# A change to a kernel

A Trainium2 kernel in raw Bass. Each change is traced through the code before it is run; then its result is given, and at the end why.

## The inputs

The reference program's inputs, by name, type and shape:

~~~text
x: float32 [12500, 128]
src: int32 [400000]
dst: int32 [400000]
edge_attr_64: float32 [400000, 64]
L0_gnn_node_W1: float32 [128, 64]
L0_gnn_node_b1: float32 [64]
L0_gnn_node_W2: float32 [64, 64]
L0_gnn_node_b2: float32 [64]
L0_gnn_edge_W1: float32 [64, 64]
L0_gnn_edge_b1: float32 [64]
L0_gnn_edge_W2: float32 [64, 64]
L0_gnn_edge_b2: float32 [64]
L0_gnn_msg_W1: float32 [192, 64]
L0_gnn_msg_b1: float32 [64]
L0_gnn_msg_W2: float32 [64, 64]
L0_gnn_msg_b2: float32 [64]
L0_gnn_upd_W1: float32 [192, 64]
L0_gnn_upd_b1: float32 [64]
L0_gnn_upd_W2: float32 [64, 128]
L0_gnn_upd_b2: float32 [128]
L0_gnn_ln_g: float32 [128]
L0_gnn_ln_b: float32 [128]
~~~

## The kernel

This version passes the check below. Parts that the changes do not touch are left out, as marked.

~~~python
import numpy as np
import concourse.bass as bass
import concourse.mybir as mybir
from contextlib import ExitStack
F32, I32 = mybir.dt.float32, mybir.dt.int32
ALU, ACT, AX = mybir.AluOpType, mybir.ActivationFunctionType, mybir.AxisListType
ds = bass.ds
P = 128
H = 64
D = 128
W = 64
TILES = 5
UE = TILES * P
HALF = UE // 2
ROUND = 25
CHUNKS = [5, 4, 4, 4, 4, 4]
SLOT_AT = [0, 5]
RING = 5
HOTS = 3
BRING = 9
BLAG = BRING - 1
LEAD = 5
GN = 500
GJ = 4
# ... lines 25 to 30 stand in the diff
def build(nc, a, out):
    with ExitStack() as stack:
        program(nc, a, out, stack)
def program(nc, a, out, stack):
    def sb(name, shape, dt):
        return stack.enter_context(nc.sbuf_tensor(name, shape, dt))
    def ps(name, shape, dt=F32):
        return stack.enter_context(nc.psum_tensor(name, shape, dt))
    def sem(name):
        return stack.enter_context(nc.semaphore(name))
    N = a["x"].shape[0]
    E = a["edgeT"].shape[1]
    UNITS = E // UE
    GROUPS = N // GN
    ROUNDS = UNITS // ROUND
    WINDOWS = -(-N // W)
    NPAD = N + W
    assert UNITS * UE == E and ROUNDS * ROUND == UNITS and GROUPS * GN == N and ROUNDS == GROUPS
    assert sum(CHUNKS) == ROUND and LEAD + max(AT.values()) < ROUND
    PAIRS = -(-N // (2 * NB))
    whole = N // (2 * NB)
    left = N - whole * 2 * NB
    assert PAIRS == whole + 1 and 0 < left <= NB and left % GJ == 0
    pair_of = [(k * 2 * NB, 2, NB) for k in range(whole)] + [(whole * 2 * NB, 1, left)]
    a_table = nc.dram_tensor("a_table", (NPAD, H), F32, kind="Internal").ap()
# ... lines 56 to 64 stand in the diff
    w_e1 = sb("w_e1", [P, P], F32)
    b_e1 = sb("b_e1", [P, 1], F32)
    w_n1 = sb("w_n1", [D, H], F32)
    b_n1 = sb("b_n1", [P, 1], F32)
    n2T = sb("n2T", [H, H], F32)
    e2T = sb("e2T", [H, H], F32)
    m2T = sb("m2T", [H, H], F32)
    wm1 = sb("wm1", [H, 3, H], F32)
    u1g = sb("u1g", [H, H], F32)
    vecs = sb("vecs", [H, 3], F32)
    b_m1 = sb("b_m1", [1, H], F32)
    ones = sb("ones", [P, P], F32)
    w_ab = sb("w_ab", [P, 2 * H], F32)
    b_ab = sb("b_ab", [P, 2, H], F32)
    w_ux = sb("w_ux", [D, H], F32)
    w_ug = sb("w_ug", [H + 1, H], F32)
    b_u1 = sb("b_u1", [H, 1], F32)
    w_u2 = sb("w_u2", [H + 1, D], F32)
# ... lines 83 to 94 stand in the diff
    SR = 3
    xT = [work[:, k * 2 * NB:(k + 1) * 2 * NB] for k in range(XR)]
# ... lines 97 to 105 stand in the diff
    dst_raw = sb("dst_raw", [P, TILES], I32)
    src_raw = sb("src_raw", [P, TILES], I32)
    dst_f = sb("dst_f", [P, TILES], F32)
    a_rows = sb("a_rows", [P, TILES, H], F32)
    iota_k = sb("iota_k", [P, W], F32)
    def piece_of_work(k, rows, shape=None):
        t = work[0:rows, k * BANK:(k + 1) * BANK]
# ... lines 113 to 123 stand in the diff
    rstd = sb("rstd", [GP, GJ], F32)
    var = sb("var", [GP, GJ], F32)
    half = sb("half", [GP, GJ], F32)
    bits = sb("bits", [GP, GJ], I32)
    p_hid = ps("p_hid", [P, 2, BANK])
# ... lines 129 to 135 stand in the diff
    p_w, p_a, p_u, p_flag = p_last[:, 0:2 * H], p_last[:, 2 * H:3 * H], p_last[0:H + 1, 3 * H:5 * H], p_last[0:1, 400:401]
    spans = [(k, min(BANK, UNITS - k), bank) for k, bank in zip(range(0, UNITS, BANK), (p_const, p_last))]
    assert spans[-1][0] + spans[-1][1] == UNITS
    CUT = BANK // 4
    pieces = [(k + at, min(CUT, c - at), at, bank) for k, c, bank in spans for at in range(0, c, CUT)]
    ends = sb("ends", [P, 2, len(pieces)], F32)
    s_wx = sem("x_layer_in")
    s_bx = sem("x_bias_in")
    s_wf = sem("first_fold_in")
    s_w = sem("weights_in")
    s_bias = sem("biases_in")
    s_dst = sem("dst_in")
    s_src = sem("src_in")
    s_x = [sem(f"x_in{i}") for i in range(XR)]
    s_const = sem("constants")
    s_pool = sem("pool_constants")
    s_fold = sem("folded")
    s_fcopy = sem("folded_copied")
    s_h = sem("hidden_psum")
    s_n1 = sem("hidden_done")
    s_ab = sem("ab_psum")
    s_abc = sem("ab_copied")
    s_sta = [sem(f"a_stored{i}") for i in range(SR)]
    s_stb = [sem(f"b_stored{i}") for i in range(SR)]
    s_pad = sem("pad_stored")
    s_sf = sem("start_float")
    s_ends = sem("piece_ends")
    s_local = sem("local_dst")
    s_sp = sem("start_spread")
    s_v = sem("vector_chain")
    s_bad = sem("bad_sum")
    s_flag = sem("flag_done")
    e_in = [sem(f"e_in{i}") for i in range(2)]
# ... lines 169 to 179 stand in the diff
    marks = {str(e.engine): sem(f"mark{n}") for n, e in enumerate((nc.sync, nc.gpsimd, nc.tensor, nc.scalar, nc.vector))}
    gen = {n: sem("gen_" + n) for n in ("in", "b", "hid_mm", "hid", "pre_mm", "pre", "msg", "hot", "sum", "done", "v")}
    bias_loads = [(vecs[:, 0:1], a["node_b2"].unsqueeze(1)), (vecs[:, 1:2], a["edge_b2"].unsqueeze(1)),
                  (b_m1[:, :], a["msg_b1"].unsqueeze(0))]
# ... lines 184 to 189 stand in the diff
        (w_e1[0:H, 0:H], a["edge_W1"]), (w_e1[H:P, H:P], a["edge_W1"]),
        (b_e1[0:H, :], a["edge_b1"].unsqueeze(1)), (b_e1[H:P, :], a["edge_b1"].unsqueeze(1)),
        (w_ux[:, :], a["upd_W1"][0:D, :]), (b_u1[:, :], a["upd_b1"].unsqueeze(1)),
        (w_u2[0:H, :], a["upd_W2"]), (w_u2[H:H + 1, :], a["upd_b2"].unsqueeze(0)),
        (ln_g[:, :], a["ln_g"].partition_broadcast(P)), (ln_b[:, :], a["ln_b"].partition_broadcast(P)),
    ]
    s_w2 = sem("later_weights_in")
    s_ux = sem("up_x_in")
    s_um = sem("up_mean")
    s_uu = sem("up_hidden_psum")
    s_uh = sem("up_hidden")
    s_ud = sem("up_psum")
    s_uv = sem("up_vector_chain")
    s_uo = sem("up_result")
    s_out = sem("out_stored")
    def stores(k, which):
        return len([n for n in range(k) if n % SR == which])
    def table_rows(table, k):
        first, gs, n = pair_of[k]
        return table[first:first + gs * n, :].rearrange("(g p j) n -> p g (j n)", g=gs, j=GJ)
    def staged(k, which):
        _, gs, n = pair_of[k]
        return to_ab[0:n // GJ, k % SR, which, 0:gs * GJ, :].rearrange("p (g j) n -> p g (j n)", j=GJ)
    def sync_nodes(eng):
        LAG = 3
        eng.dma_start(w_n1[:, :], a["node_W1"]).then_inc(s_wx, 16)
        for k in range(PAIRS + LAG):
            if k < PAIRS:
                first, gs, n = pair_of[k]
                if k >= XR:
                    eng.wait_ge(s_h, k - XR + 1)
                eng.dma_start(xT[k % XR][:, 0:gs * n], a["xT"][:, first:first + gs * n]).then_inc(s_x[k % XR], 16)
            if k == 0:
                for rows in (slice(0, H), slice(H, P)):
                    eng.dma_start(b_n1[rows, :], a["node_b1"].unsqueeze(1)).then_inc(s_bx, 16)
            if k == 1:
                for to, of in bias_loads:
                    eng.dma_start(to, of).then_inc(s_bias, 16)
            if k == 4:
                eng.dma_start(src[:, 0:FIRST], a["src"][:, 0:FIRST]).then_inc(s_src, 16)
# ... lines 230 to 233 left out
        eng.dma_start(src[:, FIRST:], a["src"][:, FIRST:]).then_inc(s_src, 16)
    def a_table_stored(eng):
        for i in range(SR):
            eng.wait_ge(s_sta[i], 16 * stores(PAIRS, i))
        eng.wait_ge(s_pad, 16)
    def pool_nodes(eng):
        eng.iota(iota[:, :], [[1, W]], base=0, channel_multiplier=0,
                 allow_small_or_imprecise_dtypes=True).then_inc(s_pool, 1)
        eng.iota(iota_p[:, :], [[0, 1]], base=-H, channel_multiplier=1,
                 allow_small_or_imprecise_dtypes=True).then_inc(s_pool, 1)
        eng.memset(pad[:, :], 0.0).then_inc(s_pool, 1)
        eng.iota(must[:, ROUND + LEAD:], [[GN, ROUNDS - 1], [0, ROUND]], base=GN, channel_multiplier=0,
                 allow_small_or_imprecise_dtypes=True).then_inc(s_pool, 1)
        eng.memset(agg[:, :], 0.0).then_inc(s_pool, 1)
        eng.wait_ge(s_pool, 3)
        eng.dma_start(a_table[N:NPAD, :], pad[:, :]).then_inc(s_pad, 16)
        for k in range(PAIRS):
            eng.wait_ge(s_abc, k + 1)
            eng.dma_start(table_rows(a_table, k), staged(k, 0)).then_inc(s_sta[k % SR], 16)
        for i in range(SR):
            eng.wait_ge(s_stb[i], 16 * stores(PAIRS, i))
    def scalar_nodes(eng):
        for to, of in first_fold:
            eng.dma_start(to, of).then_inc(s_wf, 16)
        eng.wait_ge(s_bx, 32)
        for k in range(PAIRS):
            if k < PAIRS:
                _, gs, n = pair_of[k]
                eng.wait_ge(s_h, k + 1)
                if k >= SR:
                    eng.wait_ge(s_ab, k - SR + 1)
# ... lines 265 to 270 stand in the diff
            if k == 5:
                eng.dma_start(dst[:, :], a["dst"]).then_inc(s_dst, 16)
        for to, of in later_loads:
            eng.dma_start(to, of).then_inc(s_w2, 16)
    def tensor_nodes(eng):
        mm = eng.matmul
        def node_hidden(k):
# ... lines 278 to 284 stand in the diff
            last.then_inc(s_h, 1)
        def node_tables(k):
            _, gs, n = pair_of[k]
            eng.wait_ge(s_n1, k + 1)
            if k >= 2:
                eng.wait_ge(s_abc, k - 1)
            rows = n // GJ
            for j in range(GJ):
                for g in range(gs):
                    last = mm(p_ab[k % 2][0:rows, g, j * 2 * H:(j + 1) * 2 * H],
                              n1[k % SR][g * H:(g + 1) * H, j * rows:(j + 1) * rows], w_ab[g * H:(g + 1) * H, :],
                              start=True, stop=True)
            last.then_inc(s_ab, 1)
        eng.wait_ge(s_wx, 16)
        node_hidden(0)
# ... lines 300 to 304 left out
        for k, part in enumerate((0, 0, 1)):
            mm(p_a, vecs[:, part:part + 1].to_broadcast([H, P]), wm1[:, k, :], start=k == 0, stop=False)
# ... lines 307 to 309 left out
        for k in range(PAIRS):
            if 0 < k < PAIRS - 1:
# ... lines 312 to 318 left out
            if k == STARTS_AT:
                eng.wait_ge(s_sf, 1)
                eng.wait_ge(s_fcopy, 4)
                for at, c, bank in spans:
                    last = mm(bank[:, 0:c], ones[0:1, :], startf[:, at:at + c], start=True, stop=True)
                last.then_inc(s_sp, 1)
        eng.wait_ge(s_v, 8)
        mm(p_flag, bad[:, 2:3], ones[:, 0:1], start=True, stop=True).then_inc(s_bad, 1)
        eng.wait_ge(s_abc, PAIRS)
# ... lines 328 to 330 left out
    def vector_nodes(eng):
        eng.memset(ones[:, :], 1.0).then_inc(s_const, 1)
        eng.memset(must[:, 0:ROUND + LEAD], 0.0)
        eng.memset(b_ab[:, 1, :], 0.0)
        eng.memset(w_e1[0:H, H:P], 0.0)
        eng.memset(w_e1[H:P, 0:H], 0.0).then_inc(s_const, 1)
        eng.memset(msg[:, :, :, H:2 * H], 1.0).then_inc(s_const, 1)
        eng.wait_ge(s_fold, 1)
        eng.tensor_copy(w_ab[:, :], p_w).then_inc(s_fcopy, 1)
        eng.tensor_copy(b_ab[:, 0, :], p_a).then_inc(s_fcopy, 1)
        def late_fold():
            eng.wait_ge(s_fold, 2)
            eng.tensor_copy(w_ug[:, :], p_u[:, 0:H]).then_inc(s_fcopy, 1)
            eng.tensor_copy(wa_ring[0:H, :, :], p_u[0:H, H:2 * H].unsqueeze(1).to_broadcast([H, RING, H])).then_inc(s_fcopy, 1)
        def window_starts():
            eng.wait_ge(s_dst, 16)
            first = dst[0:1, :].rearrange("p (u t) -> p u t", t=TILES)[:, :, 0]
            eng.tensor_copy(win_start[:, :], first).then_inc(s_v, 1)
            eng.tensor_copy(startf[:, :], first).then_inc(s_sf, 1)
# ... lines 350 to 359 stand in the diff
            at0, c, at, bank = pieces[piece]
            def step():
                def view(t):
                    return t.rearrange("p (u t) -> p u t", t=TILES)
                eng.wait_ge(s_v, 1)
                eng.wait_ge(s_sf, 1)
                eng.tensor_tensor(view(local(at0 * TILES, (at0 + c) * TILES)), view(dst[:, at0 * TILES:(at0 + c) * TILES]),
                                  bank[:, at:at + c].unsqueeze(2).to_broadcast([P, c, TILES]),
                                  ALU.subtract).then_inc(s_local, 1)
            return step
        def schedule():
            eng.wait_ge(s_pool, 4)
            eng.wait_ge(s_v, 3)
            eng.tensor_tensor(ahead[:, :], startf[:, :], must[:, 0:UNITS], ALU.subtract).then_inc(s_v, 1)
            eng.wait_ge(s_v, 4)
            eng.tensor_reduce(behind[:, 0:1], ahead[:, :], AX.X, ALU.min).then_inc(s_v, 1)
            eng.wait_ge(s_v, 5)
            eng.tensor_scalar(behind[:, 1:2], behind[:, 0:1], 0.0, None, ALU.is_lt).then_inc(s_v, 1)
        def marks_of_bad():
            eng.wait_ge(s_v, 6)
            eng.tensor_scalar(bad[:, 0:1], spread[:, 0:1], float(W), None, ALU.is_ge)
            eng.tensor_scalar(bad[:, 1:2], spread[:, 1:2], 0.0, None, ALU.is_lt).then_inc(s_v, 1)
            eng.wait_ge(s_v, 7)
            eng.tensor_tensor(bad[:, 2:3], bad[:, 0:1], bad[:, 1:2], ALU.add).then_inc(s_v, 1)
        def piece_end(which, op, piece):
            at0, c, _, _ = pieces[piece]
            def step():
                eng.wait_ge(s_local, piece + 1)
                eng.tensor_reduce(ends[:, which, piece:piece + 1], local(at0 * TILES, (at0 + c) * TILES), AX.X, op)\
# ... lines 389 to 394 left out
        steps = [local_dst(n) for n in range(len(pieces))]
        steps += [piece_end(0, ALU.max, n) for n in range(len(pieces))]
        steps += [piece_end(1, ALU.min, n) for n in range(len(pieces))]
        beside = {5: [late_fold], STARTS_AT - 1: [window_starts], STARTS_AT: [window_spread], STARTS_AT + 1: steps[0:2]}
        for k in range(PAIRS):
            _, gs, n = pair_of[k]
# ... lines 401 to 407 left out
            rows, parts = n // GJ, gs * GJ
            eng.tensor_tensor(to_ab[0:rows, s, :, 0:parts, :].rearrange("p t q n -> p q t n"),
                              p_ab[k % 2][0:rows, 0:gs, :].rearrange("p g (j t n) -> p (g j) t n", j=GJ, t=2),
                              b_ab[0:rows, :, :].unsqueeze(1).to_broadcast([rows, parts, 2, H]), ALU.add).then_inc(s_abc, 1)
            for step in beside.get(k, []):
                step()
        for step in steps[2:] + [both_ends, schedule, marks_of_bad, constants]:
            step()
        eng.memset(u_hid[H:H + 1, :], 1.0)
        eng.wait_ge(s_bad, 1)
        eng.tensor_copy(flags[:, 0:1], p_flag)
        eng.tensor_tensor(flags[:, 1:2], p_flag, behind[:, 1:2], ALU.add).then_inc(s_flag, 1)
    def wait_alone(eng, s, value):
        eng.wait_ge(s, value)
        eng.sem_inc(marks[str(eng.engine)], 1)
    def chunk_of(i):
        c = next(c for c in range(len(CHUNKS)) if i < sum(CHUNKS[:c + 1]))
        return c, i - sum(CHUNKS[:c])
    def spot(i):
        c, at = chunk_of(i)
        return SLOT_AT[c % 2] + at
    def chunk_value(r, c, each):
# ... lines 430 to 448 stand in the diff
            for at in sorted(steps):
# ... lines 450 to 456 stand in the diff
                general(eng)
            with eng.Fori(0, GROUPS) as g:
                for at in sorted(steps):
# ... lines 460 to 485 stand in the diff
            if at == 0:
# ... lines 487 to 510 stand in the diff
    def hidden_mm(eng, r, i):
        c, at = chunk_of(i)
        if at == 0:
            wait_alone(eng, e_in[c % 2], chunk_value(r, c, 32))
        eng.matmul(p_hid[:, i % 2, 0:HALF], w_e1[:, :], e_ring[:, spot(i), :], start=True, stop=True)\
           .then_inc(hid_mm, 1)
    def tensor_round(eng, r, g, steps):
        hidden_mm(eng, r, 0)
        hidden_mm(eng, r, 1)
        for i in range(ROUND):
            done = r * ROUND + i + 1
            wait_alone(eng, a_in[i % RING], a_value(r, i))
            wait_alone(eng, hot_ok, done)
# ... lines 524 to 535 stand in the diff
        window_sums(eng, ROUND - 1).then_inc(sum_mm, 1)
    def scalar_round(eng, r, g, steps):
        def front(i):
            eng.wait_ge(hid_mm, r * ROUND + i + 1)
            scalar_hidden(eng, i, i % 2).then_inc(hid_ok, 1)
        front(0)
# ... lines 542 to 549 stand in the diff
        def front(i):
            c, at = chunk_of(i)
            u = r * ROUND + i
            eng.tensor_tensor(hot_ring[:, i % HOTS, :, :],
                              dst[:, ds(u * TILES, TILES)].bitcast(F32).unsqueeze(2).to_broadcast([P, TILES, W]),
# ... lines 555 to 561 stand in the diff
            start = eng.value_load(win_start[0:1, ds(u, 1)], min_val=0, max_val=N - 1)
            eng.wait_ge(sum_mm, u + 1)
            window = agg[:, ds(start, W)]
            wait_alone(eng, sum_ok, u + 1)
# ... lines 566 to 576 stand in the diff
                steps[i](eng, g, r * ROUND + i + 1)
        add_sums(ROUND - 1)
    def nothing(eng):
        pass
    def up_load(eng, g, u):
        eng.dma_start(u_xT[:, :], a["xT"][:, ds(g * GN, GN)]).then_inc(s_ux, 16)
        eng.dma_start(u_x[:, :, :], a["x"][ds(g * GN, GN), :].rearrange("(p j) n -> p j n", j=GJ)).then_inc(s_ux, 16)
    def up_store(eng, g, u):
        wait_alone(eng, s_uo, g + 1)
        eng.dma_start(out[ds(g * GN, GN), :].rearrange("(p j) n -> p j n", j=GJ), o[:, :, :]).then_inc(s_out, 16)
    def up_stored(eng, g, u):
        wait_alone(eng, s_out, g * 16 + 16)
    def up_layer1(eng, g, u):
        wait_alone(eng, s_ux, g * 32 + 32)
        wait_alone(eng, s_um, g + 1)
        eng.matmul(p_up, w_ux[:, :], u_xT[:, :], start=True, stop=False)
        eng.matmul(p_up, w_ug[:, :], mean[:, :], start=False, stop=True).then_inc(s_uu, 1)
    def up_layer2(eng, g, u):
        wait_alone(eng, s_uh, g + 1)
        for j in range(GJ):
            last = eng.matmul(p_down[:, j * D:(j + 1) * D], u_hid[:, j:GN:GJ], w_u2[:, :], start=True, stop=True)
        last.then_inc(s_ud, 1)
    def up_hidden(eng, g, u):
        wait_alone(eng, s_uu, g + 1)
        eng.activation(u_hid[0:H, :], p_up, ACT.Silu, bias=b_u1[:, :]).then_inc(s_uh, 1)
    NEWTON = 3
    ROOT_GUESS = 0x5F3759DF
    MOMENTS = 5 + 3 * NEWTON
    LINKS = 7 + 2 * MOMENTS
    def link(eng, g, k, ins):
        ins.then_inc(s_uv, 1)
        wait_alone(eng, s_uv, g * LINKS + k)
    def up_mean(eng, g, u):
# ... lines 610 to 619 stand in the diff
        link(eng, g, k, last)
        for j in range(GJ):
            last = eng.bn_aggr(mv[:, j, :], stats[:, j, :])
        link(eng, g, k + 1, last)
        link(eng, g, k + 2, eng.tensor_scalar(var[:, :], mv[:, :, 1], EPS, None, ALU.add))
        link(eng, g, k + 3, eng.tensor_scalar(bits[:, :], var[:, :].bitcast(I32), 1, None, ALU.logical_shift_right))
        link(eng, g, k + 4, eng.tensor_scalar(rstd[:, :].bitcast(I32), bits[:, :], -1, ROOT_GUESS, ALU.mult, ALU.add))
        for n in range(NEWTON):
            m = k + 5 + 3 * n
            link(eng, g, m, eng.tensor_tensor(half[:, :], rstd[:, :], rstd[:, :], ALU.mult))
            link(eng, g, m + 1, eng.scalar_tensor_tensor(half[:, :], half[:, :], -0.5, var[:, :], ALU.mult, ALU.mult))
            link(eng, g, m + 2, eng.scalar_tensor_tensor(rstd[:, :], half[:, :], 1.5, rstd[:, :], ALU.add, ALU.mult))
    def normed(eng, to):
        for j in range(GJ):
            last = eng.tensor_scalar(to[:, j, :], y[:, j, :], mv[:, j, 0:1], rstd[:, j:j + 1], ALU.subtract, ALU.mult)
        return last
    def wide(t):
        return t[0:GP, :].unsqueeze(1).to_broadcast([GP, GJ, D])
    def up_sum(eng, g, u):
        wait_alone(eng, s_ud, g + 1)
        link(eng, g, 3, eng.tensor_tensor(y[:, :, :], p_down.rearrange("p (j n) -> p j n", n=D), u_x[:, :, :], ALU.add))
        moments(eng, g, 4)
    def up_norm1(eng, g, u):
        link(eng, g, 4 + MOMENTS, normed(eng, z))
    def up_affine(eng, g, u):
        link(eng, g, 5 + MOMENTS, eng.tensor_tensor(z[:, :, :], z[:, :, :], wide(ln_g), ALU.mult))
        link(eng, g, 6 + MOMENTS, eng.tensor_tensor(z[:, :, :], z[:, :, :], wide(ln_b), ALU.add))
    def up_sum2(eng, g, u):
        link(eng, g, 7 + MOMENTS, eng.tensor_tensor(y[:, :, :], z[:, :, :], u_x[:, :, :], ALU.add))
        moments(eng, g, 8 + MOMENTS)
    def up_norm2(eng, g, u):
        normed(eng, o).then_inc(s_uo, 1)
    sync_updates = {AT["load"]: up_load, AT["store"]: up_store, AT["stored"]: up_stored}
    tensor_updates = {AT["up"]: up_layer1, AT["down"]: up_layer2}
    scalar_updates = {AT["hidden"]: up_hidden}
    vector_updates = {AT["mean"]: up_mean, AT["sum"]: up_sum, AT["norm1"]: up_norm1, AT["affine"]: up_affine,
                      AT["sum2"]: up_sum2, AT["norm2"]: up_norm2}
    def sync_general(eng):
        with eng.Fori(0, UNITS) as u:
            wait_alone(eng, gen["done"], u + 1)
            for part in range(2):
                eng.dma_start(e_ring[part * H:(part + 1) * H, 0, :], a["edgeT"][:, ds(u * UE + part * HALF, HALF)])\
                   .then_inc(gen["in"], 16)
            eng.dma_start(src_raw[:, :], a["src"][:, ds(u * TILES, TILES)]).then_inc(gen["in"], 16)
            eng.dma_start(dst_raw[:, :], a["dst"][:, ds(u * TILES, TILES)]).then_inc(gen["in"], 16)
# ... lines 665 to 671 stand in the diff
                eng.indirect_dma_start(b_ring[:, 0, k, :], None, b_table,
                                       bass.IndirectOffsetOnAxis(ap=src_raw[:, k:k + 1], axis=0))\
                   .then_inc(gen["b"], 16)
                eng.indirect_dma_start(a_rows[:, k, :], None, a_table,
                                       bass.IndirectOffsetOnAxis(ap=dst_raw[:, k:k + 1], axis=0))\
                   .then_inc(gen["b"], 16)
    def tensor_general(eng):
        with eng.Fori(0, UNITS) as u:
            wait_alone(eng, gen["in"], 64 * u + 64)
            eng.matmul(p_hid[:, 0, 0:HALF], w_e1[:, :], e_ring[:, 0, :], start=True, stop=True).then_inc(gen["hid_mm"], 1)
            wait_alone(eng, gen["hid"], u + 1)
            for k in range(TILES):
                last = eng.matmul(p_pre[:, 0, k * H:(k + 1) * H], comb[0:H, 0, k * P:(k + 1) * P], wa_ring[0:H, 0, :],
                                  start=True, stop=True)
            last.then_inc(gen["pre_mm"], 1)
            wait_alone(eng, gen["msg"], u + 1)
            with eng.Fori(0, WINDOWS) as k:
                wait_alone(eng, gen["hot"], u * WINDOWS + k + 1)
                window_sums(eng, 0).then_inc(gen["sum"], 1)
    def scalar_general(eng):
        with eng.Fori(0, UNITS) as u:
# ... lines 693 to 707 stand in the diff
            with eng.Fori(0, WINDOWS) as k:
                here = links + 3 + 2 * k
                eng.tensor_scalar(iota_k[:, :], iota_k[:, :], float(W), None, ALU.add).then_inc(gen["v"], 1)
                wait_alone(eng, gen["v"], here + 1)
                eng.tensor_tensor(hot_ring[:, 0, :, :], dst_f[:, :].unsqueeze(2).to_broadcast([P, TILES, W]),
                                  iota_k[:, :].unsqueeze(1).to_broadcast([P, TILES, W]), ALU.is_equal)\
                   .then_inc(gen["hot"], 1)
                wait_alone(eng, gen["sum"], u * WINDOWS + k + 1)
                window = agg[:, ds(k * W, W)]
                eng.tensor_tensor(window, window, p_sum[:, 0, 0:W], ALU.add).then_inc(gen["v"], 1)
                wait_alone(eng, gen["v"], here + 2)
            eng.sem_inc(gen["done"], 1)
    with nc.Block() as block:
# ... lines 721 to 727 stand in the diff
            pool_nodes(eng)
            eng.wait_ge(s_src, 16)
            pool_gathers(eng, range(EARLY))
            eng.wait_ge(s_src, 32)
            eng.wait_ge(s_flag, 1)
            outside = eng.value_load(flags[0:1, 0:1], min_val=0, max_val=2 * P)
            with eng.If(outside == 0):
                pool_gathers(eng, range(EARLY, UNITS))
            with eng.Else():
                pool_general(eng)
# ... lines 738 to 744 stand in the diff
        @block.scalar
# ... lines 746 to 759 stand in the diff
            "upd_W1", "upd_b1", "upd_W2", "upd_b2", "ln_g", "ln_b"]
    d = {k: g[k] for k in keep}
    d["xT"] = g["x"].T
    d["edgeT"] = g["edge_attr_64"].T
    for k in ("node_W2", "edge_W2", "msg_W2"):
        d[k + "T"] = g[k].T
# ... lines 766 to 771 stand in the diff
    from concourse.bass_utils import run_bass_kernel_spmd
    nc = bacc.Bacc("TRN2", target_bir_lowering=False, num_devices=1)
    arrays = {f"in_{k}": t for k, t in _laid_out(inputs).items()}
    aps = {k[3:]: nc.dram_tensor(k, t.shape, mybir.dt.from_np(t.dtype), kind="ExternalInput").ap()
           for k, t in arrays.items()}
    out = nc.dram_tensor("out", inputs["x"].shape, F32, kind="ExternalOutput").ap()
    build(nc, aps, out)
    r = run_bass_kernel_spmd(nc, [arrays], core_ids=[0])
    return r.results[0]["out"]
~~~

## The check

Each version is built for the chip and then run in the instruction-level simulator with its race detector on. The run must end, and the outputs must be finite and agree with the reference within bounds. A version can fail by a data race, a semaphore race, a deadlock, NaN or inf, wrong values, a read of memory that it has not written, or a refusal by the build. The simulator fills memory that was never written with NaN and refuses most reads of bytes that still belong to an earlier tile.

## Change 1, to the kernel above

~~~diff
--- before.py
+++ after.py
@@ -25,6 +25,13 @@
 GP = GN // GJ
 NB = 512
 EPS = 1e-5
+SPECIAL = [2, 4, 7, 9, 12, 14, 17, 19, 22, 24]
+COLS = dict(vector=80, scalar=48)
+COLBUF = 5
+LEADIN = 3
+HALF_AT = 13
+LIST_AT = (21, 8)
+LOAD = 32
 AT = dict(load=0, mean=0, up=1, hidden=2, down=3, sum=4, norm1=5, affine=6, sum2=7, norm2=8,
           store=13, stored=15)
 BANK = 512
@@ -56,9 +63,10 @@
     b_table = nc.dram_tensor("b_table", (N, H), F32, kind="Internal").ap()
     agg = sb("agg", [P, NPAD], F32)
     dst = sb("dst", [P, E // P], I32)
+    shared = sb("shared", [P, N], F32)
+    nT, upper = shared[0:H, :], shared[H:P, :]
     src = sb("src", [P, E // P], I32)
     win_start = sb("win_start", [1, UNITS], I32)
-    win_from = sb("win_from", [P, UNITS], F32)
     flags = sb("flags", [1, 2], I32)
     iota = sb("iota", [P, W], F32)
     iota_p = sb("iota_p", [P, 1], F32)
@@ -83,12 +91,16 @@
     ln_g = sb("ln_g", [P, D], F32)
     ln_b = sb("ln_b", [P, D], F32)
     e_ring = sb("e_ring", [P, sum(CHUNKS[:2]), HALF], F32)
-    dst_ring = sb("dst_ring", [P, sum(CHUNKS[:2]), UE], I32)
+    in_ring = sum(CHUNKS[:2]) * UE
+    dst_ring = upper[:, 0:in_ring].bitcast(I32).rearrange("p (s c) -> p s c", c=UE)
+    win_from = upper[:, in_ring:in_ring + UNITS]
+    lists = upper[0:1, in_ring + UNITS:].bitcast(I32)
+    colbuf = sb("colbuf", [H, COLBUF, P], F32)
+    ident = sb("ident", [P, P], F32)
     b_ring = sb("b_ring", [P, BRING, TILES, H], F32)
     wa_ring = sb("wa_ring", [P, RING, H], F32)
     hot_ring = sb("hot_ring", [P, HOTS, TILES, W], F32)
     comb = sb("comb", [P, 2, UE], F32)
-    pre = sb("pre", [P, 2, TILES, H], F32)
     msg = sb("msg", [P, 2, TILES, 2 * H], F32)
     work = sb("work", [P, 8 * BANK], F32)
     XR = 4
@@ -97,9 +109,9 @@
     n1 = [comb[:, 0, 0:NB], comb[:, 1, 0:NB], b_ring[:, 0:2, :, :].rearrange("p s t n -> p (s t n)")[:, 0:NB]]
     to_ab = sb("to_ab", [P, SR, 2, 2 * GJ, H], F32)
     pad = sb("pad", [W, H], F32)
-    startf = sb("startf", [1, UNITS], F32)
-    ahead = sb("ahead", [1, UNITS], F32)
-    must = sb("must", [1, LEAD + ROUNDS * ROUND], F32)
+    rows = e_ring[0:1, :, :].rearrange("p s c -> p (s c)")
+    startf, ahead = rows[:, 0:UNITS], rows[:, UNITS:2 * UNITS]
+    must = rows[:, 2 * UNITS:2 * UNITS + LEAD + ROUNDS * ROUND]
     spread = sb("spread", [P, 2], F32)
     bad = sb("bad", [P, 3], F32)
     behind = sb("behind", [1, 2], F32)
@@ -113,11 +125,9 @@
         return t.rearrange("p (j n) -> p j n", n=D) if shape else t[:, 0:GN]
     u_xT = piece_of_work(0, D)
     u_x = piece_of_work(1, GP, True)
-    inv = piece_of_work(2, H)
     mean = piece_of_work(3, H + 1)
     u_hid = piece_of_work(4, H + 1)
     y = piece_of_work(5, GP, True)
-    z = piece_of_work(6, GP, True)
     o = piece_of_work(7, GP, True)
     stats = sb("stats", [GP, GJ, 6], F32)
     mv = sb("mv", [GP, GJ, 2], F32)
@@ -129,7 +139,8 @@
     p_pre = ps("p_pre", [P, 2, BANK])
     p_sum = ps("p_sum", [P, 2, BANK])
     p_last = ps("p_last", [P, BANK])
-    p_up, p_down = p_last[0:H, 0:GN], p_last[0:GP, :]
+    p_up, p_inv, p_down = p_last[0:H, 0:GN], p_last[0:H, 0:GN], p_last[0:GP, :]
+    z = p_down.rearrange("p (j n) -> p j n", n=D)
     p_const = ps("p_const", [P, BANK])
     p_iota, p_row = p_const[:, 0:W], p_const[H:P, W:W + 1]
     p_ab = [p_pre[:, :, :], p_sum[:, :, :]]
@@ -169,11 +180,15 @@
     d_in = [sem(f"dst_row_in{i}") for i in range(2)]
     a_in = [sem(f"a_in{i}") for i in range(RING)]
     b_in = [sem(f"b_in{i}") for i in range(BRING)]
+    list_in = [sem(f"column_list_in{i}") for i in range(2)]
+    lead_in = sem("first_columns_in")
+    s_nt = sem("nodes_kept")
+    col_ok = dict(vector=sem("columns_by_vector"), scalar=sem("columns_by_scalar"))
+    second_mm = sem("second_mm")
     hid_mm = sem("hid_mm")
     hid_ok = sem("hid_ok")
     hot_ok = sem("hot_ok")
     pre_mm = sem("pre_mm")
-    pre_ok = sem("pre_ok")
     msg_ok = sem("msg_ok")
     sum_mm = sem("sum_mm")
     sum_ok = sem("sum_ok")
@@ -184,6 +199,12 @@
     first_fold = [(n2T[:, :], a["node_W2T"]), (wm1[:, :, :], a["msg_W1"].rearrange("(w k) n -> k w n", k=H))]
     fold_loads = [(e2T[:, :], a["edge_W2T"]), (m2T[:, :], a["msg_W2T"]), (u1g[:, :], a["upd_W1"][D:D + H, :]),
                   (vecs[:, 2:3], a["msg_b2"].unsqueeze(1))]
+    def by(who, units):
+        return COLS[who] * len(SPECIAL) * units // ROUND
+    whole_round = {who: by(who, ROUND) for who in COLS}
+    first_cols = {who: by(who, LEADIN) for who in COLS}
+    at_list = dict(vector=0, scalar=first_cols["vector"] + whole_round["vector"])
+    assert sum(COLS.values()) == P and len(SPECIAL) % COLBUF == 0
     EARLY = BLAG
     FIRST = EARLY * TILES
     later_loads = [
@@ -265,6 +286,11 @@
                 eng.activation(n1[k % SR][0:gs * H, 0:n].rearrange("k (j p) -> k j p", j=GJ),
                                p_hid[0:gs * H, k % 2, 0:n].rearrange("k (p j) -> k j p", j=GJ),
                                ACT.Silu, bias=b_n1[0:gs * H, :]).then_inc(s_n1, 1)
+                first, _, _ = pair_of[k]
+                for g in range(gs):
+                    last = eng.activation(nT[:, first + g * n:first + (g + 1) * n], p_hid[g * H:(g + 1) * H, k % 2, 0:n],
+                                          ACT.Silu, bias=b_n1[g * H:(g + 1) * H, :])
+                last.then_inc(s_nt, 1)
             if k < len(fold_loads):
                 to, of = fold_loads[k]
                 eng.dma_start(to, of).then_inc(s_w, 16)
@@ -278,7 +304,7 @@
             _, gs, n = pair_of[k]
             eng.wait_ge(s_x[k % XR], 16 * (k // XR + 1))
             if k >= 2:
-                eng.wait_ge(s_n1, k - 1)
+                eng.wait_ge(s_nt, k - 1)
             for g in range(gs):
                 last = mm(p_hid[g * H:(g + 1) * H, k % 2, 0:n], w_n1[:, :], xT[k % XR][:, g * n:(g + 1) * n],
                           start=True, stop=True)
@@ -350,10 +376,12 @@
         def window_spread():
             eng.wait_ge(s_sp, 1)
             for at, c, bank in spans:
-                last = eng.tensor_copy(win_from[H:P, at:at + c], bank[H:P, 0:c])
+                last = eng.tensor_copy(win_from[:, at:at + c], bank[H:P, 0:c])
         def constants():
             eng.wait_ge(s_pool, 2)
             eng.wait_ge(s_local, len(pieces))
+            eng.tensor_scalar(ident[:, 0:W], iota[:, :], float(-H), iota_p[:, :], ALU.add, ALU.is_equal)
+            eng.tensor_scalar(ident[:, W:P], iota[:, :], iota_p[:, :], None, ALU.is_equal)
             eng.tensor_copy(p_iota, iota[:, :])
             eng.tensor_copy(p_row, iota_p[H:P, :]).then_inc(s_const, 1)
         def local_dst(piece):
@@ -430,19 +458,42 @@
         return each * ((len(CHUNKS) // 2) * r + c // 2 + 1)
     def b_slot(i):
         return i % BLAG if i < ROUND - 1 else BLAG
+    def gathered(i):
+        return [k for k in range(TILES) if not (i in SPECIAL and k == TILES - 1)]
     def b_value(r, i):
-        each = 16 * TILES
-        if i == ROUND - 1:
-            return each * (r + 1)
-        return each * ((ROUND // BLAG) * r + i // BLAG + 1)
+        each = [16 * len(gathered(j)) for j in range(ROUND) if b_slot(j) == b_slot(i)]
+        so_far = [16 * len(gathered(j)) for j in range(i + 1) if b_slot(j) == b_slot(i)]
+        return sum(each) * r + sum(so_far)
+    def cols_value(who, r, i):
+        k = SPECIAL.index(i)
+        chunk = next(c for c in range(-1, i) if by(who, c + 1 + LEADIN) >= COLS[who] * (k + 1))
+        return r * ROUND + chunk + 2
+    def copied_columns(eng, who, copy, first, last):
+        for q in range(first, last, LOAD):
+            n = min(LOAD, last - q)
+            _, nodes = nc.values_load_multi_w_load_instructions(
+                lists[:, at_list[who] + q:at_list[who] + q + n], engines=[eng.engine], min_val=0, max_val=N - 1,
+                skip_runtime_bounds_check_because="an edge's source is a node")
+            of = [nT[:, ds(node, 1)] for node in nodes]
+            for j in range(n):
+                if j % 3 == 0:
+                    for ap in of[j:j + 3]:
+                        eng.lower_ap(ap)
+                special, at = divmod(q + j, COLS[who])
+                at += COLS["vector"] if who == "scalar" else 0
+                end = copy(colbuf[:, special % COLBUF, at:at + 1], of[j])
+        return end
+    def list_part(who, half):
+        cut = by(who, HALF_AT + LEADIN)
+        return (first_cols[who], cut) if half == 0 else (cut, first_cols[who] + whole_round[who])
     def a_value(r, i):
         return 16 * ((ROUND // RING) * r + i // RING + 1)
-    def choose(eng, before, body, general, steps):
+    def choose(eng, first, body, general, steps):
         eng.wait_ge(s_flag, 1)
         outside = eng.value_load(flags[0:1, 0:1], min_val=0, max_val=2 * P)
         off_schedule = eng.value_load(flags[0:1, 1:2], min_val=0, max_val=2 * P + 1)
         with eng.If(off_schedule == 0):
-            before(eng)
+            first(eng)
             body(eng, 0, None, {})
             with eng.Fori(0, GROUPS - 1) as g:
                 body(eng, g + 1, g, {LEAD + at: step for at, step in steps.items()})
@@ -450,7 +501,7 @@
                 steps[at](eng, GROUPS - 1, ROUNDS * ROUND + 1)
         with eng.Else():
             with eng.If(outside == 0):
-                before(eng)
+                first(eng)
                 with eng.Fori(0, ROUNDS) as r:
                     body(eng, r, None, {})
             with eng.Else():
@@ -460,26 +511,47 @@
                     steps[at](eng, g, None)
     def second_layer(eng, k, i):
         return eng.matmul(p_pre[:, i % 2, k * H:(k + 1) * H], comb[:, i % 2, k * P:(k + 1) * P],
-                          wa_ring[:, i % RING, :], start=True, stop=True)
+                          wa_ring[:, i % RING, :], start=k == 0, stop=False)
+    def source_term(eng, i, slot):
+        n = len(gathered(i))
+        last = eng.matmul(p_pre[:, i % 2, 0:n * H], ident[:, :],
+                          b_ring[:, slot, 0:n, :].rearrange("p k n -> p (k n)"), start=False, stop=n == TILES)
+        if i in SPECIAL:
+            last = eng.matmul(p_pre[:, i % 2, n * H:(n + 1) * H], colbuf[:, SPECIAL.index(i) % COLBUF, :],
+                              w_ab[0:H, H:2 * H], start=False, stop=True)
+        return last
     def window_sums(eng, i):
         for k in range(TILES):
             last = eng.matmul(p_sum[:, i % 2, 0:W], msg[:, i % 2, k, :],
                               hot_ring[:, i % HOTS, k, :], start=k == 0, stop=k == TILES - 1)
         return last
-    def add_src(eng, i, slot):
-        return eng.tensor_tensor(pre[:, i % 2, :, :],
-                                 p_pre[:, i % 2, 0:TILES * H].rearrange("p (k n) -> p k n", n=H),
-                                 b_ring[:, slot, :, :], ALU.add)
-    def scalar_message(eng, i):
-        return eng.activation(msg[:, i % 2, :, 0:H], pre[:, i % 2, :, :], ACT.Silu)
+    def scalar_message(eng, i, of):
+        return eng.activation(msg[:, i % 2, :, 0:H], of, ACT.Silu)
     def scalar_hidden(eng, i, bank):
         for part in range(2):
             rows = slice(part * H, (part + 1) * H)
             last = eng.activation(comb[0:H, i % 2, part * HALF:(part + 1) * HALF], p_hid[rows, bank, 0:HALF],
                                   ACT.Silu, bias=b_e1[rows, :])
         return last
-    def sync_before(eng):
+    def load_list(eng, r, half, done):
+        for who in COLS:
+            at, to = list_part(who, half)
+            eng.dma_start(lists[:, at_list[who] + at:at_list[who] + to],
+                          a["cols_" + who][ds(r * whole_round[who] + at, to - at)].unsqueeze(0)).then_inc(done, 16)
+    def sync_first(eng):
+        for who in COLS:
+            n = first_cols[who]
+            eng.dma_start(lists[:, at_list[who]:at_list[who] + n], a["cols_" + who][0:n].unsqueeze(0)).then_inc(lead_in, 16)
+        load_list(eng, 0, 0, list_in[0])
         a_table_stored(eng)
+    def vector_first(eng):
+        eng.wait_ge(lead_in, 32)
+        eng.wait_ge(s_nt, PAIRS)
+        copied_columns(eng, "vector", eng.tensor_copy, 0, first_cols["vector"]).then_inc(col_ok["vector"], 1)
+    def scalar_first(eng):
+        eng.wait_ge(lead_in, 32)
+        eng.wait_ge(s_nt, PAIRS)
+        copied_columns(eng, "scalar", eng.copy, 0, first_cols["scalar"]).then_inc(col_ok["scalar"], 1)
     def sync_round(eng, r, g, steps):
         for i in range(ROUND):
             c, at = chunk_of(i)
@@ -487,24 +559,30 @@
                 n = CHUNKS[c]
                 first = r * (ROUND * UE) + i * UE
                 here = slice(spot(i), spot(i) + n)
-                wait_alone(eng, pre_mm, r * ROUND + i + LEAD - CHUNKS[c - 1])
+                wait_alone(eng, second_mm, r * ROUND + i + LEAD - CHUNKS[c - 1])
                 cols = a["edgeT"][:, ds(first, n * UE)].rearrange("k (u c) -> k u c", c=UE)
                 for part in range(2):
                     eng.dma_start(e_ring[part * H:(part + 1) * H, here, :], cols[:, :, part * HALF:(part + 1) * HALF])\
                        .then_inc(e_in[c % 2], 16)
-                eng.dma_start(dst_ring[H:P, here, :].rearrange("p u c -> p (u c)"),
+                eng.dma_start(dst_ring[:, here, :].rearrange("p u c -> p (u c)"),
                               a["dst_row"][ds(first, n * UE)].partition_broadcast(H)).then_inc(d_in[c % 2], 16)
             start = eng.value_load(win_start[0:1, ds(r * ROUND + i, 1)], min_val=0, max_val=N - 1)
-            wait_alone(eng, pre_mm, r * ROUND + i + 1)
+            wait_alone(eng, second_mm, r * ROUND + i + 1)
             eng.dma_start(wa_ring[H:P, i % RING, :], a_table[ds(start, W), :]).then_inc(a_in[i % RING], 16)
+            if i in LIST_AT:
+                half = LIST_AT.index(i)
+                copied = r * ROUND + (HALF_AT + 1 if half == 0 else 1)
+                wait_alone(eng, col_ok["vector"], copied)
+                wait_alone(eng, col_ok["scalar"], copied)
+                load_list(eng, r + 1 - half, half, list_in[half])
             if i in steps:
                 steps[i](eng, g, None)
     def pool_gathers(eng, units):
         for u in units:
             r, i = divmod(u, ROUND)
             if u >= BLAG:
-                wait_alone(eng, pre_ok, u - BLAG + 1)
-            for k in range(TILES):
+                wait_alone(eng, pre_mm, u - BLAG + 1)
+            for k in gathered(i):
                 eng.indirect_dma_start(b_ring[:, b_slot(i), k, :], None, b_table,
                                        bass.IndirectOffsetOnAxis(ap=src[:, u * TILES + k:u * TILES + k + 1], axis=0))\
                    .then_inc(b_in[b_slot(i)], 16)
@@ -524,12 +602,17 @@
             eng.wait_ge(hid_ok, done)
             for k in range(TILES):
                 last = second_layer(eng, k, i)
-            last.then_inc(pre_mm, 1)
+            last.then_inc(second_mm, 1)
             if i + 2 < ROUND:
                 hidden_mm(eng, r, i + 2)
             if i >= 1:
-                eng.wait_ge(msg_ok, r * ROUND + i)
+                eng.wait_ge(msg_ok, done - 1)
                 window_sums(eng, i - 1).then_inc(sum_mm, 1)
+            wait_alone(eng, b_in[b_slot(i)], b_value(r, i))
+            if i in SPECIAL:
+                for who in COLS:
+                    wait_alone(eng, col_ok[who], cols_value(who, r, i))
+            source_term(eng, i, b_slot(i)).then_inc(pre_mm, 1)
             if i in steps:
                 steps[i](eng, g, None)
         eng.wait_ge(msg_ok, r * ROUND + ROUND)
@@ -542,8 +625,12 @@
         for i in range(ROUND):
             if i + 1 < ROUND:
                 front(i + 1)
-            eng.wait_ge(pre_ok, r * ROUND + i + 1)
-            scalar_message(eng, i).then_inc(msg_ok, 1)
+            if i in (0, HALF_AT):
+                wait_alone(eng, list_in[i // HALF_AT], 32 * r + 32)
+            copied_columns(eng, "scalar", eng.copy, by("scalar", i + LEADIN), by("scalar", i + LEADIN + 1))\
+                .then_inc(col_ok["scalar"], 1)
+            eng.wait_ge(pre_mm, r * ROUND + i + 1)
+            scalar_message(eng, i, p_pre[:, i % 2, 0:TILES * H].rearrange("p (k n) -> p k n", n=H)).then_inc(msg_ok, 1)
             if i in steps:
                 steps[i](eng, g, None)
     def vector_round(eng, r, g, steps):
@@ -555,7 +642,7 @@
                               p_iota.unsqueeze(1).to_broadcast([P, TILES, W]), ALU.is_equal)
             if at == 0:
                 wait_alone(eng, d_in[c % 2], chunk_value(r, c, 16))
-            eng.scalar_tensor_tensor(comb[H:P, i % 2, :], dst_ring[H:P, spot(i), :], win_from[H:P, ds(u, 1)],
+            eng.scalar_tensor_tensor(comb[H:P, i % 2, :], dst_ring[:, spot(i), :], win_from[:, ds(u, 1)],
                                      p_row.to_broadcast([H, UE]), ALU.subtract, ALU.is_equal).then_inc(hot_ok, 1)
         def add_sums(i):
             u = r * ROUND + i
@@ -566,11 +653,14 @@
             eng.tensor_tensor(window, window, p_sum[:, i % 2, 0:W], ALU.add).then_inc(sum_ok, 1)
         front(0)
         for i in range(ROUND):
+            if i == 1:
+                wait_alone(eng, second_mm, r * ROUND + 1 + LEAD)
             if i + 1 < ROUND:
                 front(i + 1)
-            wait_alone(eng, b_in[b_slot(i)], b_value(r, i))
-            eng.wait_ge(pre_mm, r * ROUND + i + 1 + LEAD)
-            add_src(eng, i, b_slot(i)).then_inc(pre_ok, 1)
+            if i in (0, HALF_AT):
+                wait_alone(eng, list_in[i // HALF_AT], 32 * r + 32)
+            copied_columns(eng, "vector", eng.tensor_copy, by("vector", i + LEADIN), by("vector", i + LEADIN + 1))\
+                .then_inc(col_ok["vector"], 1)
             if i >= 1:
                 add_sums(i - 1)
             if i in steps:
@@ -610,10 +700,10 @@
         cols = ds(g * GN, GN)
         if u is not None:
             wait_alone(eng, sum_ok, u)
-        link(eng, g, 1, eng.tensor_scalar(inv[:, :], agg[H:2 * H, cols], 1.0, None, ALU.max))
-        link(eng, g, 2, eng.reciprocal(inv[:, :], inv[:, :]))
+        link(eng, g, 1, eng.tensor_scalar(p_inv, agg[H:2 * H, cols], 1.0, None, ALU.max))
+        link(eng, g, 2, eng.reciprocal(p_inv, p_inv))
         eng.tensor_scalar(mean[H:H + 1, :], agg[H:H + 1, cols], 1.0, None, ALU.min)
-        eng.tensor_tensor(mean[0:H, :], agg[0:H, cols], inv[:, :], ALU.mult).then_inc(s_um, 1)
+        eng.tensor_tensor(mean[0:H, :], agg[0:H, cols], p_inv, ALU.mult).then_inc(s_um, 1)
     def moments(eng, g, k):
         for j in range(GJ):
             last = eng.bn_stats(stats[:, j, :], y[:, j, :])
@@ -665,7 +755,7 @@
     def pool_general(eng):
         a_table_stored(eng)
         for u in range(EARLY):
-            eng.wait_ge(b_in[b_slot(u)], 16 * TILES)
+            eng.wait_ge(b_in[b_slot(u)], 16 * len(gathered(u)))
         with eng.Fori(0, UNITS) as u:
             wait_alone(eng, gen["in"], 64 * u + 64)
             for k in range(TILES):
@@ -693,15 +783,17 @@
             wait_alone(eng, gen["hid_mm"], u + 1)
             scalar_hidden(eng, 0, 0).then_inc(gen["hid"], 1)
             wait_alone(eng, gen["pre"], u + 1)
-            scalar_message(eng, 0).then_inc(gen["msg"], 1)
+            scalar_message(eng, 0, b_ring[:, 0, :, :]).then_inc(gen["msg"], 1)
     def vector_general(eng):
         with eng.Fori(0, UNITS) as u:
             links = u * (3 + 2 * WINDOWS)
             wait_alone(eng, gen["b"], 32 * TILES * u + 32 * TILES)
             wait_alone(eng, gen["pre_mm"], u + 1)
-            add_src(eng, 0, 0).then_inc(gen["v"], 1)
+            rows = b_ring[:, 0, :, :]
+            eng.tensor_tensor(rows, p_pre[:, 0, 0:TILES * H].rearrange("p (k n) -> p k n", n=H), rows, ALU.add)\
+               .then_inc(gen["v"], 1)
             wait_alone(eng, gen["v"], links + 1)
-            eng.tensor_tensor(pre[:, 0, :, :], pre[:, 0, :, :], a_rows[:, :, :], ALU.add).then_inc(gen["pre"], 1)
+            eng.tensor_tensor(rows, rows, a_rows[:, :, :], ALU.add).then_inc(gen["pre"], 1)
             eng.tensor_copy(dst_f[:, :], dst_raw[:, :]).then_inc(gen["v"], 1)
             eng.tensor_scalar(iota_k[:, :], iota[:, :], float(-W), None, ALU.add).then_inc(gen["v"], 1)
             wait_alone(eng, gen["v"], links + 3)
@@ -721,7 +813,7 @@
         @block.sync
         def _(eng):
             sync_nodes(eng)
-            choose(eng, sync_before, sync_round, sync_general, sync_updates)
+            choose(eng, sync_first, sync_round, sync_general, sync_updates)
             eng.wait_ge(s_out, 16 * GROUPS)
         @block.gpsimd
         def _(eng):
@@ -738,7 +830,8 @@
         @block.tensor
         def _(eng):
             tensor_nodes(eng)
-            eng.sem_inc(pre_mm, LEAD)
+            eng.wait_ge(s_nt, PAIRS)
+            eng.sem_inc(second_mm, LEAD)
             eng.wait_ge(s_w2, 16 * len(later_loads))
             eng.wait_ge(s_const, 4)
             choose(eng, nothing, tensor_round, tensor_general, tensor_updates)
@@ -746,14 +839,14 @@
         def _(eng):
             scalar_nodes(eng)
             eng.wait_ge(s_w2, 16 * len(later_loads))
-            choose(eng, nothing, scalar_round, scalar_general, scalar_updates)
+            choose(eng, scalar_first, scalar_round, scalar_general, scalar_updates)
         @block.vector
         def _(eng):
             vector_nodes(eng)
             eng.sem_inc(sum_ok, 1)
             eng.sem_inc(gen["done"], 1)
             eng.wait_ge(s_pool, 5)
-            choose(eng, nothing, vector_round, vector_general, vector_updates)
+            choose(eng, vector_first, vector_round, vector_general, vector_updates)
 def _laid_out(inputs):
     g = {k.removeprefix("L0_gnn_"): np.asarray(t) for k, t in inputs.items()}
     keep = ["x", "node_W1", "node_b1", "node_b2", "edge_W1", "edge_b1", "edge_b2", "msg_W1", "msg_b1", "msg_b2",
@@ -766,6 +859,10 @@
     for k in ("src", "dst"):
         d[k] = g[k].reshape(-1, P).T
     d["dst_row"] = g["dst"].reshape(-1)
+    special = g["src"].reshape(-1, ROUND, TILES, P)[:, SPECIAL, TILES - 1, :]
+    for who, (first, last) in dict(vector=(0, COLS["vector"]), scalar=(COLS["vector"], P)).items():
+        part = special[:, :, first:last].reshape(special.shape[0], -1)
+        d["cols_" + who] = np.concatenate([part, np.zeros_like(part[0:1])]).reshape(-1)
     return {k: np.ascontiguousarray(t) for k, t in d.items()}
 def kernel(**inputs):
     import concourse.bacc as bacc
~~~

### Trace

1. The hunks, in order.
- Constants: SPECIAL, COLS, COLBUF=5, LEADIN=3, HALF_AT=13, LIST_AT=(21, 8), LOAD=32.
- Buffers: `shared` [P, N] holds `nT` on partitions 0-63 and `dst_ring`, `win_from`, `lists` on 64-127. `colbuf` and `ident` are new; `pre` goes.
- `startf`, `ahead`, `must` become views of `e_ring` row 0.
- `inv` and `z` move into `p_last`.
- Semaphores: `second_mm`, `col_ok`, `list_in`, `lead_in`, `s_nt` are added; `pre_ok` goes.
- Node phase: a second activation writes `nT`; `node_hidden` waits on `s_nt`.
- `constants` builds `ident`; `win_from` and `dst_ring` lose their row index.
- `b_value`, `cols_value` and `copied_columns` serve fewer gathers.
- `second_layer` leaves its group open; `source_term` closes it on the tensor engine; the message reads `p_pre`.
- `sync_round`, `pool_gathers`, `tensor_round`, `scalar_round` and `vector_round` get new waits; `add_src` goes.
- Update steps, general path and host layout follow.

2. Views in `upper`. `in_ring` is 9*640 = 5760 columns, then UNITS, then lists. `by("vector", n)` is 32n and `by("scalar", n)` is 480n//25, so the lists need 96+800+57+480 = 1433 words. `assert ... ROUNDS == GROUPS` gives N = 20*UNITS; for UNITS = 525, 7718 of 10500 columns are used. `nT` lies on other partitions. The SBUF total is not formed here.

3. Row 0 of `e_ring`. Three arrays need 3*UNITS+5 words of 2880. Could an edge load overwrite them early? Every engine passes `eng.wait_ge(s_flag, 1)` in `choose` before a round load, and `s_flag` follows `schedule`, their last reader. This closes.

4. `ident`. `iota_p` holds p-64. Columns 0-63 compare j-64 with p-64, and columns 64-127 compare j with p-64. Both give the identity. The increment of `s_const` to 4 comes after both instructions, and the tensor engine waits for 4.

5. PSUM group in `p_pre`. The second layer uses `start=k == 0`, so k=0 clears the bank's bits over all four quadrants. The other four write disjoint columns whose bits are clear, so they overwrite. `source_term` has start=False and adds. This agrees with the Trainium skill's page on PSUM about `has_written`. The matmuls in between go to `p_hid` and `p_sum`, so the open group is undisturbed.

6. Reuse of `p_pre`: second_layer(i) needs message(i-2) finished. Iteration i-1 executes `eng.wait_ge(msg_ok, done - 1)`, which is message i-2. At i=0 the round's closing wait covers all messages. This closes.

7. Column ring. Special s uses slot s%5. At vector trip 0, indices 96-127 belong to special 1; at trip 21, indices 768-799 complete special 9; at trip 24, indices 864-895 belong to specials 10 and 11, the next round's 0 and 1. For trip 13, indices 512-543 are special 6, slot 1, last read by special 1 in unit 4. Vector has passed `sum_mm` for unit 11 by then, which follows source_term(4) in tensor order. For i=24, `cols_value` finds chunk 21, so the wait is r*25+23: one lead increment plus trips 0 to 21. The counts match.

8. Lists. Half 0 is reloaded at sync unit 21 after `copied` = r*25+14, meaning trips 0 to 12, which read up to by(16), the cut. Half 1 is loaded at unit 8 after the preceding round's trip 24. Vector and scalar wait at trips 0 and 13 for 32r+32. No cycle appears: unit 8 of sync needs only second_mm for unit 8 and earlier copies. The host appends a zero round, so r+1 stays in bounds.

9. `add_src` is gone, and with it vector's waits on `b_in` and `pre_mm` and the increment of `pre_ok`. What did those order? First, `comb[H:P, i%2]`: front(i+1) overwrites what second_layer(i-1) read. For i>=2, add_sums(i-2) in trip i-1 waited `sum_mm`, and window_sums(i-2) is issued after second_layer(i-1). Matmuls complete in program order by the Trainium skill's tensor page. For i=1 the new `second_mm` wait at r*25+1+LEAD covers second_layer(0). For i=0, add_sums(24) covers it. This closes.

10. `hot_ring`: front(i+1) overwrites the slot read by window_sums(i-2), which trip i-1 waited for. `msg[:, i%2]`: message(i) follows source_term(i), issued after window_sums(i-1). Both close.

11. `p_sum[:, i%2]`: window_sums(j) starts a group in a bank that add_sums(j-2) must have read. Inside the loop, window_sums(i-1) at iteration i needs add_sums(i-3). The wait `hot_ok` for i+1 means front(i), issued in vector trip i-1, after add_sums(i-3) in trip i-2. For i=13: front(13) is in trip 12, add_sums(10) in trip 11. This closes for j=0 to 23.

12. The last trip differs. After the loop stands `eng.wait_ge(msg_ok, r * ROUND + ROUND)` then `window_sums(eng, ROUND - 1)`. This writes bank 24%2 = 0 and needs add_sums(22), which vector issues in trip 23, after front(24). The latest `hot_ok` is that front(24), so it does not cover add_sums(22).

13. Does message(24) imply it? Before the change, message(24) waited `pre_ok` from add_src(24), in vector trip 24, after add_sums(22). Now message(24) waits `pre_mm`, so source_term(24). That waits `b_in` (gathers released by `pre_mm`) and `col_ok`. Step 7 puts the vector part at trip 21 and the scalar part at scalar trip 21. Neither reaches vector trip 23.

14. Other routes: `a_in` for unit 24 comes from sync, whose last `col_ok` wait is r*25+14 at unit 21. `hid_ok` comes from scalar, which waits `hid_mm`. `list_in` is waited on at trips 0 and 13. Tensor update steps sit at trips 6 and 8 of a round. `sum_ok` is not waited on by tensor anywhere in `tensor_round`, which is printed in full. So nothing orders the read by add_sums(22) before window_sums(24).

15. Can they overlap in time? Vector trip 23 issues front(24), then 32 column copies with register loads, then add_sums(22). After front(24), the tensor engine needs second_layer(24), window_sums(23), source_term(24), one scalar message and window_sums(24). The copies make vector late, so the overwrite may even come first. The Trainium skill's PSUM page also makes a matmul write beside a vector read in one bank and quadrant a collision.

16. Remaining places. `z` and `p_inv` in `p_last` are written and read by vector between the `s_ud` and `s_um` handshakes, and each instruction takes at most one PSUM input. `node_hidden` waits `s_nt`, after both activations. The pool's early gathers are counted by `len(gathered(u))`. These close.

17. Forecast: no build refusal or deadlock shows in the printed lines. The fault is at the end of each scheduled round, first in round 0: window_sums(24) and the add of unit 22 touch `p_sum` bank 0 with no order between them. The race detector should report this before any output is compared.

Verdict before the run: it fails with a data race (chance of passing: 7 in 100).

### Result

The version failed with a data race.

~~~text
PsumBankConflict: PSUM bank conflict (core 0): PE WRITE(p_sum) and the earlier DVE READ(p_sum) both use PSUM bank 4, partitions 0-31, and nothing orders them: the earlier instruction is DVE instruction #994 and engine PE is only synchronized with DVE instructions through #961.
Prior Instruction I-32572 : DVE TensorTensor out=[dt.float32@agg_set:R[DVE_tmp_32575][[12564, 128], [1, 64]]] in=[dt.float32@agg_set:R[DVE_tmp_32575][[12564, 128], [1, 64]], dt.float32@p_sum_set:[[1024, 128], [1, 64]]] op=AluOpType.add  update:S[sum_ok]++1
Current Instruction I-12774 :  PE Matmult wait:S[msg_ok]>=25 out=[dt.float32@p_sum_set:[[1024, 128], [1, 64]]] in=[dt.float32@hot_ring_set:[[960, 128], [1, 64]], dt.float32@msg_set:[[1280, 128], [1, 128]]] start_tensor_calc=True stop_tensor_calc=False tile_size=(128, 128) tile_position=(0, 0) 
~~~

## Trying a fix

Step 12 found this fault. The PE Matmult waiting `msg_ok` >= 25 is round 0's closing `window_sums`; DVE #994 is the add of unit 22. PE knows DVE through #961, likely `front(24)`: 33 instructions back, matching step 15's 32 copies plus the add. PE must wait on `sum_ok`.

~~~diff
--- before.py
+++ after.py
@@ -616,4 +616,5 @@
             if i in steps:
                 steps[i](eng, g, None)
+        wait_alone(eng, sum_ok, r * ROUND + ROUND - 1)
         eng.wait_ge(msg_ok, r * ROUND + ROUND)
         window_sums(eng, ROUND - 1).then_inc(sum_mm, 1)
~~~

`sum_ok` starts at 1, so the add of unit 22 raises it to r*25+24, the value awaited. The next increment, by unit 23, waits for that count itself, so it cannot race. No cycle arises: that add needs only `sum_mm` for unit 22, issued in tensor iteration 23. Other rings recount cleanly across the round boundary. The remaining risk is a fault in later code that the early stop hid, or in left-out lines. Chance of passing: 84 in 100.

The patched version failed with a semaphore race.

~~~text
SemaphoreRace: The program ends on core 0 but no engine of the core is ordered after these semaphore increments. Wait for each on core 0 before the program ends (a plain Pool drain also waits for Pool's own DMAs):
  semaphore $151 column_list_in0: SP (I-1199) (incremented it to 816), SP (I-1206) (incremented it to 832)
~~~

### A second try, on top of the first

The first fault is gone: the bank conflict is not reported, and a second one that it hid now shows. SP's increments of `column_list_in0` to 816 and 832 have no engine ordered after them. `sync_first` adds 32, then every round's unit 21 adds 32 through the change's `load_list(eng, r + 1 - half, half, list_in[half])`. Vector and scalar wait for 32r+32 at trip 0 of round r, so the load made in the last round, for a round that never comes, has no waiter; 832 is 26 loads, hence 25 rounds. `list_in[1]` is loaded at unit 8 and awaited at trip 13 of the same round. The repair needs a wait for 32r+64. The end of `sync_round` serves both scheduled paths; after `choose` it would hang the general path, which loads no lists.

~~~diff
--- before.py
+++ after.py
@@ -578,4 +578,5 @@
             if i in steps:
                 steps[i](eng, g, None)
+        wait_alone(eng, list_in[0], 32 * r + 64)
     def pool_gathers(eng, units):
         for u in units:
~~~

By the end of round r the first load and r+1 reloads have been issued, so the count reaches exactly 32r+64, and 832 in the last round. SP issued those loads itself, so the wait cannot deadlock, and its next reload comes after the wait. The message lists only this semaphore, and other loads have waiters. The remaining risk is wrong values, if outputs are compared only after this end-of-program check. Chance of passing: 87 in 100.

The patched version passed the check.

The pass confirms both waits for the simulator; the patched version was not run on a chip. The `sum_ok` wait cures the bank fault. The `list_in[0]` wait gives the last list load its waiter, but adds more order than needed: sync now holds in every round, though trip 0 covers the other loads. No unit reads the words that the last load brings; its wait only keeps the program from ending before that load has landed. Waiting only after the last round would do, and so would leaving that load out.

## Why change 1 failed

Two engines that use one PSUM bank and the same partitions need an order between them; the message states that rule. `add_src` and its `pre_ok` had supplied it. The second rule is that some engine must be ordered after every DMA's semaphore increment before the program ends.

A chip is exposed too: by the page that step 15 names, a write and a read at the same time collide and the read mostly returns wrong data, and an early overwrite would lose unit 22's sums.

The trace in hindsight. The forecast was right, by the right cause; steps 12 to 14 decided it. The trace did not see the second fault: step 8 checks that the extra round stays in bounds, but not whether anything waits for its load.

Step 8 is false in "needs only second_mm for unit 8": sync waits for r*25+9 with LEAD = 5 already added, so four second layers, units 0 to 3, suffice. Waiting for unit 8 itself would be a cycle, since its `a_in` load is issued after that wait. The step's finding of no cycle stands.

Step 3's "Every engine" is false for gpsimd, which never calls `choose` and waits on `s_flag` in its own block after its early gathers. In the printed lines only sync loads `e_ring`, so that closing stands too. Step 15's "may even come first" is a guess about timing; in the simulator the vector read is the earlier one. The patched version's pass supports the closings in steps 5 to 11 for the simulator.

To carry over. When a change removes an instruction that carried a wait between two engines, list every buffer reuse that wait ordered, also by way of a third engine, and recheck the operation after the loop, where the waits of a further trip no longer help. When a change loads ahead for the next round, check that the last load is either left out or has some engine ordered after it before the program ends.
